# A change to a kernel

A Trainium2 kernel in raw Bass. Each change is traced through the code before it is run; then its result is given, and at the end why.

## The inputs

The reference program's inputs, by name, type and shape:

~~~text
x: float32 [4, 512, 512]
ctx_2048: float32 [4, 512, 512]
L0_ffn_Wr: float32 [512, 8]
L0_ffn_Wg: float32 [8, 512, 512]
L0_ffn_Wu: float32 [8, 512, 512]
L0_ffn_Wd: float32 [8, 512, 512]
~~~

## The kernel

This version passes the check below. Parts that the changes do not touch are left out, as marked.

~~~python
from contextlib import ExitStack
import concourse.bass as bass
from concourse import mybir
F32 = mybir.dt.float32
F32R = mybir.dt.float32r
BF16 = mybir.dt.bfloat16
I32 = mybir.dt.int32
U32 = mybir.dt.uint32
ALU = mybir.AluOpType
ACT = mybir.ActivationFunctionType
AX_X = mybir.AxisListType.X
ds = bass.ds
P = 128
B, S, D = 4, 512, 512
E, F, TOPK = 8, 512, 2
KC = D // P
TB = S // P
NT = B * TB
LN_EPS = 1e-5
FP8_MAX, ACT_EPS, W_EPS = 448.0, 1e-4, 1e-6
CAP = B * S + P
ZROW = E * CAP
NTILE = (TOPK * B * S + E * (P - 1)) // P
T_PAR, T_WREADY, T_ROW, T_PAD, T_FREE, T_END = 0, 40, 80, 120, 128, 136
EXP_MASK = 0x7F800000
MIN_NORMAL = 2.0 ** -6
ROUND_AT = 1.5 * 2.0 ** 20
class Chain:
    def __init__(self, eng, sem, per, i):
        self.eng, self.sem, self.per, self.start, self.n = eng, sem, per, i * per, 0
    def add(self, ins):
        ins.then_inc(self.sem, 1)
        self.n += 1
    def sync(self):
        self.eng.wait_ge(self.sem, self.start + self.n)
    def sync_alone(self, wait_alone):
        wait_alone(self.eng, self.sem, self.start + self.n)
    def link(self, ins):
        self.add(ins)
        self.sync()
    def close(self):
        assert self.n == self.per, (self.n, self.per)
def xattn_moe(nc, x, ctx_in, Wr, Wg, Wu, Wd, out):
    with ExitStack() as ctx:
        def sb(name, shape, dt):
            return ctx.enter_context(nc.sbuf_tensor(name, shape, dt))
        def sem(name):
            return ctx.enter_context(nc.semaphore(name))
        x1 = sb("x1", [P, NT, D], F32)
        wsplit = sb("wsplit", [P, 2, 3, 2, KC, F], F32R)
# ... lines 51 to 62 stand in the diff
        ones = sb("ones", [P, P], BF16)
        iot = sb("iot", [P, 64], I32)
        alti = sb("alti", [P, E], I32)
# ... lines 66 to 68 left out
        cape = sb("cape", [P, E], F32)
        eps = sb("eps", [P, 1], F32)
        stats = sb("stats", [P, 2, TB, 6], F32)
        mv = sb("mv", [P, 2, TB, 2], F32)
        sd = sb("sd", [P, 2, TB], F32)
        rstd = sb("rstd", [P, 2, TB], F32)
        nmr = sb("nmr", [P, 2, TB], F32)
        NB = TB * KC
        xmax = sb("xmax", [P, NB], F32)
        xsc = sb("xsc", [P, NB], F32)
        xinv = sb("xinv", [P, NB], F32)
        cmaxp = sb("cmaxp", [P, NB], F32)
        cmax = sb("cmax", [P, NB], F32)
        csc = sb("csc", [P, NB], F32)
        cinv = sb("cinv", [P, NB], F32)
# ... lines 84 to 98 left out
        yrow_i = sb("yrow_i", [P, NT, 2], I32)
        wmix = sb("wmix", [P, 2, NT], F32)
        count = sb("count", [P, 4, E], F32)
        tabf = sb("tabf", [P, T_END], F32)
# ... lines 103 to 121 stand in the diff
        x_rows = x.rearrange("b s d -> (b s) d")
        out_rows = out.rearrange("b s d -> (b s) d")
        weights = (Wg, Wu, Wd)
# ... lines 125 to 131 stand in the diff
        cT_formed, cT_high, cT_low = sem("cT_formed"), sem("cT_high"), sem("cT_low")
        xT_formed, xT_high, xT_low = sem("xT_formed"), sem("xT_high"), sem("xT_low")
        attn_done, x1_ready = sem("attn_done"), sem("x1_ready")
        ln2_var, ln2_sd, ln2_ready, y2_ready = sem("ln2_var"), sem("ln2_sd"), sem("ln2_ready"), sem("y2_ready")
        yT_formed, yT_ready, logits_done = sem("yT_formed"), sem("yT_ready"), sem("logits_done")
        chosen, ranks_done, slots_ready = sem("chosen"), sem("ranks_done"), sem("slots_ready")
# ... lines 138 to 144 stand in the diff
        hT_formed, hT_high, hT_low = sem("hT_formed"), sem("hT_high"), sem("hT_low")
        tiles_done, yt_ready, yt_stored = sem("tiles_done"), sem("yt_ready"), sem("yt_stored")
        exp_in, exp_done, mix_ready = sem("exp_in"), sem("exp_done"), sem("mix_ready")
        fetched = [sem(f"fetched{s}") for s in range(TB)]
        mixed, row_ready, out_stored = sem("mixed"), sem("row_ready"), sem("out_stored")
        waited = sem("waited")
        dve_q, dve_a, dve_r, dve_t, dve_m = (sem(n) for n in ("dve_q", "dve_a", "dve_r", "dve_t", "dve_m"))
        def wait_alone(eng, sem_, value):
            eng.wait_ge(sem_, value)
            eng.sem_inc(waited, 1)
        block = ctx.enter_context(nc.Block())
        @block.sync
        def _(sp):
            def load_x(b):
                sp.dma_start(x1[:, TB * b:TB * b + TB, :],
                             x_rows[S * b:S * b + S, :].rearrange("(t p) d -> p t d", p=P)).then_inc(x_loaded, 16)
            def load_ctx(b):
                sp.dma_start(ctxq[:, :, :], ctx_in[b].rearrange("(t p) d -> p t d", p=P)).then_inc(ctx_loaded, 16)
            load_ctx(0)
            load_x(0)
            sp.dma_start(wr[:, :, :], Wr.rearrange("(k p) e -> p k e", p=P)).then_inc(wr_loaded, 16)
            for b in range(1, B):
                sp.wait_ge(x_loaded, 16 * b)
                load_x(b)
            for b in range(1, B):
                sp.wait_ge(cT_formed, TB * b)
# ... lines 171 to 181 stand in the diff
                sp.dma_start(rows, grouped[ds(row, P), :]).then_inc(rows_loaded, 16)
            def store_result(t):
                sp.wait_ge(yt_ready, t + 1)
                sp.dma_start(results[ds(t * P, P), :], yt).then_inc(yt_stored, 16)
            load_rows(0)
            sp.wait_ge(rT_formed, 1)
            load_rows(1)
            sp.wait_ge(rT_formed, 2)
            load_rows(2)
            with sp.Fori(1, NTILE - 2) as t:
                sp.wait_ge(rT_formed, t + 2)
# ... lines 193 to 196 left out
            with sp.Fori(0, NT) as i:
                sp.wait_ge(row_ready, i + 1)
                sp.dma_start(out_rows[ds(i * P, P), :],
                             x1[:, ds(i, 1), :].rearrange("p a d -> p (a d)")).then_inc(out_stored, 16)
            sp.wait_ge(out_stored, 16 * NT)
        @block.gpsimd
        def _(pool):
            nc.gpsimd.memset(ident[:, :], 0.0).then_inc(pool_set, 1)
# ... lines 205 to 213 left out
            def load_weights(e, m, stage):
                src = weights[m][ds(e, 1)].rearrange("a (k p) f -> p (a k) f", p=P)
                pool.dma_start(wraw[:, stage, :, :], src).then_inc(w_loaded[stage], 16)
# ... lines 217 to 223 stand in the diff
                if last is None:
                    wait_alone(pool, w_split, count_before + 2)
                else:
                    wait_alone(pool, w_ready, last)
            def ctx_max(b):
# ... lines 229 to 270 stand in the diff
            split_weights(1, 1, 0, 2, 7, None)
            load_weights(2, 0, 0)
            split_weights(2, 1, 1, 2, 9, 2)
            load_weights(2, 1, 1)
            pool.wait_ge(table_ready, 1)
# ... lines 276 to 294 left out
            pool.wait_ge(yt_stored, 16 * NTILE)
# ... lines 296 to 300 left out
            for i in range(NT):
                if i >= TB:
                    pool.wait_ge(row_ready, i - TB + 1)
# ... lines 304 to 370 stand in the diff
                nc.scalar.activation(sg, ps_g[:, :], ACT.Silu).then_inc(silu_done, 1)
            def high_hid(t):
                act.wait_ge(hT_formed, t + 1)
                nc.scalar.activation(hT[:, 0, :, :], ps_hT[:, :].rearrange("p (k c) -> p k c", c=P),
                                     ACT.Copy).then_inc(hT_high, 1)
            def result(t, first=False):
# ... lines 377 to 379 left out
                nc.scalar.activation(yt, ps_y[:, :], ACT.Copy).then_inc(yt_ready, 1)
# ... lines 381 to 399 left out
        def _(dve):
# ... lines 401 to 411 left out
            c.close()
            c.sync()
            V.memset(small[:, 1, :], 0.0).then_inc(consts_ready, 1)
            def tiles(ap):
# ... lines 416 to 508 stand in the diff
                r.sync()
                src = rl
                for n in range(2):
                    r.link(V.tensor_reduce(top[:, n, :], src[:, :, :], AX_X, ALU.max))
                    r.link(V.tensor_tensor(eq[:, :, :], src[:, :, :], tiles(top[:, n, :]), ALU.is_equal))
                    r.link(V.tensor_tensor(eq[:, :, :], eq[:, :, :], experts(rev[:, :]), ALU.mult))
                    r.link(V.tensor_reduce(pick[:, n, :], eq[:, :, :], AX_X, ALU.max))
                    r.link(V.tensor_tensor(oh[:, n, :, :], experts(rev[:, :]), tiles(pick[:, n, :]), ALU.is_equal))
                    if n == 0:
                        r.link(V.scalar_tensor_tensor(rl2[:, :, :], oh[:, 0, :, :], -3.0e38, rl[:, :, :], ALU.mult, ALU.add))
                        src = rl2
                r.link(V.tensor_tensor(selb[:, :, :], oh[:, 0, :, :], oh[:, 1, :, :], ALU.add))
                for j in range(TB):
                    last = V.tensor_tensor(cum[:, j + 1, :], cum[:, j, :], selb[:, j, :], ALU.add)
# ... lines 523 to 528 stand in the diff
                r.add(V.tensor_copy(m_all[:, ds(TB * b, TB)], top[:, 0, :]))
                dve.wait_ge(ranks_done, b + 1)
                r.link(V.tensor_tensor(place[:, :, :], ps_small[:, TB * E:2 * TB * E].rearrange("p (t e) -> p t e", e=E),
                                       experts(cape[:, :]), ALU.add))
                for n in range(2):
                    r.link(V.tensor_tensor(eq[:, :, :], oh[:, n, :, :], place[:, :, :], ALU.mult))
                    r.link(V.tensor_reduce(slot[:, :, n], eq[:, :, :], AX_X, ALU.add))
                r.add(V.tensor_copy(slot_all[:, ds(TB * b, TB), :], slot[:, :, :]))
                if not (isinstance(b, int) and b == 0):
# ... lines 538 to 560 stand in the diff
            t.link(V.tensor_reduce(n_tiles, over, AX_X, ALU.add))
            t.link(V.tensor_copy(upto[:, 0:1], n_tiles[:, 0:1]))
# ... lines 563 to 573 left out
            t.link(V.tensor_scalar(rowc, rowc, float(P), None, ALU.mult))
            t.link(V.scalar_tensor_tensor(rowc, tabf[:, T_WREADY:T_WREADY + NTILE], float(CAP), rowc, ALU.mult, ALU.add))
            t.link(V.tensor_scalar(tabf[:, T_WREADY:T_WREADY + NTILE], tabf[:, T_WREADY:T_WREADY + NTILE], 1.0, None, ALU.add))
            idle = le[:, :, E - 1]
# ... lines 578 to 588 stand in the diff
            m.link(V.scalar_tensor_tensor(base, base, float(P), cape[:, :], ALU.mult, ALU.subtract))
            m.link(V.tensor_tensor(ohm, oh_all[:, :, :, :].rearrange("p a t e -> p (a t) e"), experts(base, 2 * NT), ALU.mult))
            m.link(V.tensor_reduce(small[:, 0:2, :].rearrange("p a t -> p (a t)"), ohm, AX_X, ALU.add))
            m.link(V.tensor_tensor(slot_all[:, :, :], slot_all[:, :, :], small[:, 0:2, :].rearrange("p a t -> p t a"), ALU.add))
            m.link(V.tensor_copy(yrow_i[:, :, :], slot_all[:, :, :]))
            V.tensor_tensor(expo, lg_all[:, :, :], m_all[:, :].unsqueeze(2).broadcast_to([P, NT, E]),
                            ALU.subtract).then_inc(exp_in, 1)
# ... lines 596 to 603 left out
            m.link(V.reciprocal(small[:, 3, :], small[:, 3, :]))
            V.tensor_tensor(wmix[:, :, :], wmix[:, :, :], small[:, 3, :].unsqueeze(1).broadcast_to([P, 2, NT]),
# ... lines 606 to 613 stand in the diff
                V.tensor_tensor(hid, ps_u[:, :], sg, ALU.mult).then_inc(hid_ready, 1)
            def low_hid(t):
                dve.wait_ge(hT_high, t + 1)
                V.tensor_tensor(hT[:, 1, :, :], ps_hT[:, :].rearrange("p (k c) -> p k c", c=P),
                                hT[:, 0, :, :].bitcast(F32), ALU.subtract).then_inc(hT_low, 1)
# ... lines 619 to 628 left out
            def mix(i, s, nth):
                dve.wait_ge(fetched[s], 32 * (nth + 1))
                xi = x1[:, ds(i, 1), :].rearrange("p a d -> p (a d)")
                V.scalar_tensor_tensor(xi, ctxq[:, s, :], wmix[:, 0, ds(i, 1)], xi, ALU.mult, ALU.add).then_inc(mixed, 1)
                dve.wait_ge(mixed, i + 1)
                V.scalar_tensor_tensor(xi, xq[:, s, :], wmix[:, 1, ds(i, 1)], xi, ALU.mult, ALU.add).then_inc(row_ready, 1)
            dve.wait_ge(mix_ready, 1)
            with dve.Fori(0, NT // TB) as q:
                for s in range(TB):
# ... lines 638 to 687 stand in the diff
                pe.wait_ge(chosen, b + 1)
                nc.tensor.matmul(ps_small[:, TB * E:2 * TB * E], before[:, :], selb[:, :, :].rearrange("p t e -> p (t e)"),
                                 start=True, stop=False)
                nc.tensor.matmul(ps_small[:, TB * E:2 * TB * E], ones[:, :], cum[:, 0:TB, :].rearrange("p t e -> p (t e)"),
# ... lines 692 to 705 stand in the diff
                pe.wait_ge(rows_loaded, 16 * (t + 1))
                for k in range(KC):
                    last = nc.tensor.transpose(ps_rT[:, k * P:(k + 1) * P], rows[:, k * P:(k + 1) * P], ident[:, :])
# ... lines 709 to 711 left out
            def gate_up(t):
                slot_ = expert_of(t)
                ready = pe.value_load(tab[0:1, ds(T_WREADY + t, 1)], min_val=1, max_val=E)
                pe.wait_ge(w_ready, ready)
                pe.wait_ge(rT_low, t + 1)
                for m, bank in ((0, ps_g), (1, ps_u)):
# ... lines 718 to 724 stand in the diff
            def down(t, first=False):
                slot_ = expert_of(t)
# ... lines 727 to 730 left out
                for k in range(KC):
                    for hp, wp in ((0, 0), (0, 1), (1, 0)):
                        last = nc.tensor.matmul(ps_y[:, :], hT[:, hp, k, :], wsplit[:, ds(slot_, 1), 2, wp, k, :],
                                                start=(n == 0), stop=(n == 3 * KC - 1))
                        n += 1
                last.then_inc(tiles_done, 1)
            def turn_hid(t):
                pe.wait_ge(hid_ready, t + 1)
                for k in range(KC):
                    last = nc.tensor.transpose(ps_hT[:, k * P:(k + 1) * P], hid[:, k * P:(k + 1) * P], ident[:, :])
# ... lines 741 to 780 left out
~~~

## The check

Each version is built for the chip and then run in the instruction-level simulator with its race detector on. The run must end, and the outputs must be finite and agree with the reference within bounds. A version can fail by a data race, a semaphore race, a deadlock, NaN or inf, wrong values, a read of memory that it has not written, or a refusal by the build. The simulator fills memory that was never written with NaN and refuses most reads of bytes that still belong to an earlier tile.

## Change 1, to the kernel above

~~~diff
--- before.py
+++ after.py
@@ -51,12 +51,11 @@
         wraw = sb("wraw", [P, 2, KC, F], F32)
         ctxq = sb("ctxq", [P, TB, D], F32)
         xq = sb("xq", [P, TB, D], F32)
-        magx = sb("magx", [P, 2, 2 * D], F32)
-        magc = sb("magc", [P, 2, 2 * D], F32)
+        magx = sb("magx", [P, 2, D], F32)
+        magc = sb("magc", [P, 2, D], F32)
         y2 = sb("y2", [P, TB, D], F32)
-        y2T = sb("y2T", [P, KC, P], F32)
-        xT = sb("xT", [P, 2, 2, KC, P], F32R)
-        hT = sb("hT", [P, 2, KC, P], F32R)
+        y2T = sb("y2T", [P, 2, KC, P], F32)
+        xT = sb("xT", [P, TB, 2, KC, P], F32R)
         wr = sb("wr", [P, KC, E], F32)
         ident = sb("ident", [P, P], F32)
         before = sb("before", [P, P], BF16)
@@ -103,19 +102,19 @@
         tab = sb("tab", [P, T_END], I32)
         small = sb("small", [P, 4, NT], F32)
         cT = wsplit[:, 1, 0, :, :, :]
-        rows = magx[:, 0, 0:D]
-        hid = magx[:, 1, 0:F]
-        sg = magx[:, 1, F:2 * F]
-        yt = magc[:, 0, 0:D]
-        zero = magc[:, 0, D:2 * D]
-        le = magc[:, 1, 0:NTILE * E].rearrange("p (t e) -> p t e", e=E)
-        le2 = magc[:, 1, 512:512 + NTILE * E].rearrange("p (t e) -> p t e", e=E)
-        over = y2T[:, 0, :].rearrange("p (e j) -> p e j", j=NT)
-        ohm = y2T[:, 0:2, :].rearrange("p k c -> p (k c)").rearrange("p (a t e) -> p (a t) e", a=2, e=E)
-        expo = y2T[:, 2, :].rearrange("p (t e) -> p t e", e=E)
-        expo2 = y2T[:, 3, :].rearrange("p (t e) -> p t e", e=E)
+        rows, hid = magx[:, 0, :], magx[:, 1, :]
+        sg, yt = magc[:, 0, :], magc[:, 1, :]
+        rT, hT = xT[:, 0, :, :, :], xT[:, 1, :, :, :]
+        zero = xq[:, 0, :]
+        spare = ctxq[:, :, :].rearrange("p t d -> p (t d)")
+        le = spare[:, 0:NTILE * E].rearrange("p (t e) -> p t e", e=E)
+        le2 = spare[:, 512:512 + NTILE * E].rearrange("p (t e) -> p t e", e=E)
+        over = spare[:, 1024:1024 + E * NT].rearrange("p (e j) -> p e j", j=NT)
+        expo = spare[:, 1152:1152 + NT * E].rearrange("p (t e) -> p t e", e=E)
+        expo2 = spare[:, 1280:1280 + NT * E].rearrange("p (t e) -> p t e", e=E)
+        ohm = spare[:, 1408:1408 + 2 * NT * E].rearrange("p (a e) -> p a e", e=E)
         ps = [ctx.enter_context(nc.psum_tensor(f"ps{i}", [P, 512], F32)) for i in range(8)]
-        ps_cT, ps_xT, ps_at, ps_yT, ps_small = ps[0:2], ps[2:4], ps[4:6], ps[6], ps[7]
+        ps_T, ps_at, ps_yT, ps_small = ps[0:4], ps[4:6], (ps[6], ps[3]), ps[7]
         ps_g, ps_u, ps_y, ps_hT, ps_rT = ps[0], ps[1], ps[4], ps[5], ps[2]
         grouped = nc.dram_tensor("grouped", [ZROW + P, D], F32, kind="Internal").ap()
         results = nc.dram_tensor("results", [NTILE * P, D], F32, kind="Internal").ap()
@@ -125,7 +124,8 @@
         x_loaded, ctx_loaded, wr_loaded = sem("x_loaded"), sem("ctx_loaded"), sem("wr_loaded")
         masks_ready, consts_ready, pool_set = sem("masks_ready"), sem("consts_ready"), sem("pool_set")
         dve_const = sem("dve_const")
-        ctx_maxed, ctx_max_all = sem("ctx_maxed"), sem("ctx_max_all")
+        ctx_maxed, ctx_max_all, ctx_scaled = sem("ctx_maxed"), sem("ctx_max_all"), sem("ctx_scaled")
+        x_scaled, ctx_quant, x_quant = sem("x_scaled"), sem("ctx_quant"), sem("x_quant")
         ln1_var, ln1_sd, ln1_ready, ln1_done = sem("ln1_var"), sem("ln1_sd"), sem("ln1_ready"), sem("ln1_done")
         ctx_biased, ctx_rounded, ctx_ready = sem("ctx_biased"), sem("ctx_rounded"), sem("ctx_ready")
         x_biased, x_rounded, xq_ready = sem("x_biased"), sem("x_rounded"), sem("xq_ready")
@@ -138,7 +138,8 @@
         scattered = sem("scattered")
         w_loaded = [sem("w_loaded0"), sem("w_loaded1")]
         w_split, w_ready = sem("w_split"), sem("w_ready")
-        counts_done, table_ready, zero_ready = sem("counts_done"), sem("table_ready"), sem("zero_ready")
+        counts_done, pads_ready = sem("counts_done"), sem("pads_ready")
+        table_ready, zero_ready = sem("table_ready"), sem("zero_ready")
         padded, rows_loaded = sem("padded"), sem("rows_loaded")
         rT_formed, rT_high, rT_low = sem("rT_formed"), sem("rT_high"), sem("rT_low")
         up_done, silu_done, hid_ready = sem("up_done"), sem("silu_done"), sem("hid_ready")
@@ -171,11 +172,12 @@
                 load_ctx(b)
             sp.wait_ge(zero_ready, 1)
             sp.dma_start(grouped[ZROW:ZROW + P, :], zero).then_inc(padded, 16)
-            sp.wait_ge(table_ready, 1)
+            sp.wait_ge(pads_ready, 1)
             for e in range(E):
                 pad = sp.value_load(tab[0:1, T_PAD + e:T_PAD + e + 1], min_val=0, max_val=ZROW - P)
                 sp.dma_start(grouped[ds(pad, P), :], zero).then_inc(padded, 16)
             sp.wait_ge(padded, 16 * (E + 1))
+            sp.wait_ge(table_ready, 1)
             sp.wait_ge(scattered, 16 * 2 * NT)
             def load_rows(t):
                 row = sp.value_load(tab[0:1, ds(T_ROW + t, 1)], min_val=0, max_val=ZROW)
@@ -217,7 +219,7 @@
             def split_weights(m, slot_, stage, nth, count_before, last):
                 wait_alone(pool, w_loaded[stage], 16 * (nth + 1))
                 high, low = wsplit[:, slot_, m, 0, :, :], wsplit[:, slot_, m, 1, :, :]
-                nc.gpsimd.tensor_copy(high, wraw[:, stage, :, :]).then_inc(w_split, 1)
+                nc.gpsimd.tensor_scalar(high, wraw[:, stage, :, :], 1.0, 1.0, ALU.mult, ALU.mult).then_inc(w_split, 1)
                 pool.wait_ge(w_split, count_before + 1)
                 nc.gpsimd.tensor_tensor(low, wraw[:, stage, :, :], high.bitcast(F32),
                                         ALU.subtract).then_inc(w_split if last is None else w_ready, 1)
@@ -229,42 +231,48 @@
                 wait_alone(pool, ctx_maxed, b + 1)
                 nc.gpsimd.partition_all_reduce(cmax[:, :], cmaxp[:, :], P,
                                                bass.bass_isa.ReduceOp.max).then_inc(ctx_max_all, 1)
-            def round_off(b):
-                for h in range(2):
-                    pool.wait_ge(ctx_biased, 2 * b + h + 1)
-                    v = ctxq[:, 2 * h:2 * h + 2, :]
-                    nc.gpsimd.tensor_tensor(v, v, magc[:, h, :].rearrange("p (t d) -> p t d", d=D),
-                                            ALU.subtract).then_inc(ctx_rounded, 1)
-                for h in range(2):
-                    pool.wait_ge(x_biased, 2 * b + h + 1)
-                    v = xq[:, 2 * h:2 * h + 2, :]
-                    nc.gpsimd.tensor_tensor(v, v, magx[:, h, :].rearrange("p (t d) -> p t d", d=D),
-                                            ALU.subtract).then_inc(x_rounded, 1)
-            def scatter(b):
-                wait_alone(pool, slots_ready, b + 1)
-                for j in range(TB):
+            def quantise_x(b):
+                wait_alone(pool, x_scaled, b + 1)
+                for j in range(TB):
+                    for k in range(KC):
+                        v = xq[:, j, k * P:(k + 1) * P]
+                        last = nc.gpsimd.tensor_scalar(v, v, xinv[:, KC * j + k:KC * j + k + 1], 1.0, ALU.mult, ALU.mult)
+                    last.then_inc(x_quant, 1)
+            def round_off(b, j, buf, mag, biased, rounded):
+                pool.wait_ge(biased, TB * b + j + 1)
+                nc.gpsimd.tensor_tensor(buf[:, j, :], buf[:, j, :], mag[:, j % 2, :], ALU.subtract).then_inc(rounded, 1)
+            def scatter(b, tiles_):
+                if tiles_[0] == 0:
+                    wait_alone(pool, slots_ready, b + 1)
+                for j in tiles_:
                     for c in range(2):
                         nc.gpsimd.indirect_dma_start(
                             grouped[:, :], bass.IndirectOffsetOnAxis(ap=slot_i[:, j, c:c + 1], axis=0),
                             y2[:, j, :], None).then_inc(scattered, 16)
+            def ctx_and_x(b, routed=None):
+                ctx_max(b)
+                quantise_x(b)
+                for j in range(TB):
+                    round_off(b, j, ctxq, magc, ctx_biased, ctx_rounded)
+                for h in range(2):
+                    if routed is not None:
+                        scatter(routed, (2 * h, 2 * h + 1))
+                    for j in (2 * h, 2 * h + 1):
+                        round_off(b, j, xq, magx, x_biased, x_rounded)
             for m in range(2):
                 load_weights(0, m, m)
-            ctx_max(0)
-            round_off(0)
-            ctx_max(1)
-            round_off(1)
-            scatter(0)
             split_weights(0, 0, 0, 0, 0, None)
             load_weights(0, 2, 0)
+            ctx_and_x(0)
+            ctx_and_x(1)
             with pool.Fori(1, B - 1) as b:
-                ctx_max(b + 1)
-                round_off(b + 1)
-                scatter(b)
+                ctx_and_x(b + 1, b - 1)
+            scatter(B - 2, range(TB))
             split_weights(1, 0, 1, 0, 2, None)
             load_weights(1, 0, 1)
-            scatter(B - 1)
             split_weights(2, 0, 0, 1, 4, 1)
             load_weights(1, 1, 0)
+            scatter(B - 1, range(TB))
             pool.wait_ge(attn_done, NT)
             split_weights(0, 1, 1, 1, 5, None)
             load_weights(1, 2, 1)
@@ -304,67 +312,85 @@
                 fetch(i, i % TB)
         @block.scalar
         def _(act):
-            def ln1(b):
+            def ln1_deviation(b):
                 act.wait_ge(ln1_var, b + 1)
                 nc.scalar.activation(sd[:, 0, :], mv[:, 0, :, 1], ACT.Sqrt, bias=eps[:, :]).then_inc(ln1_sd, 1)
+            def ln1(b):
                 act.wait_ge(ln1_ready, b + 1)
+                if not (isinstance(b, int) and b == 0):
+                    act.wait_ge(xT_formed, TB * b)
                 for j in range(TB):
                     xj = x1[:, ds(TB * b + j, 1), :].rearrange("p a d -> p (a d)")
-                    nc.scalar.activation(xq[:, j, :], xj, ACT.Identity, bias=nmr[:, 0, j:j + 1],
-                                         scale=rstd[:, 0, j:j + 1]).then_inc(ln1_done, 1)
+                    last = nc.scalar.activation(xq[:, j, :], xj, ACT.Identity, bias=nmr[:, 0, j:j + 1],
+                                                scale=rstd[:, 0, j:j + 1])
+                last.then_inc(ln1_done, 1)
+            def scale_blocks(b, j, buf, factors, before_, count_before_, after_):
+                act.wait_ge(before_, count_before_)
+                for k in range(KC):
+                    v = buf[:, j, k * P:(k + 1) * P]
+                    last = nc.scalar.activation(v, v, ACT.Copy, scale=factors[:, KC * j + k:KC * j + k + 1])
+                last.then_inc(after_, 1)
+            def quantise_ctx(b, j):
+                scale_blocks(b, j, ctxq, cinv, ctx_scaled, b + 1, ctx_quant)
             def dequantise(b):
-                for buf, scales, rounded, ready in ((ctxq, csc, ctx_rounded, ctx_ready), (xq, xsc, x_rounded, xq_ready)):
-                    for j in range(TB):
-                        if j % 2 == 0:
-                            act.wait_ge(rounded, 2 * b + j // 2 + 1)
-                        for k in range(KC):
-                            v = buf[:, j, k * P:(k + 1) * P]
-                            nc.scalar.activation(v, v, ACT.Copy, scale=scales[:, KC * j + k:KC * j + k + 1]).then_inc(ready, 1)
-            def attention(b):
+                for j in range(TB):
+                    scale_blocks(b, j, ctxq, csc, ctx_rounded, TB * b + j + 1, ctx_ready)
+                for j in range(TB):
+                    scale_blocks(b, j, xq, xsc, x_rounded, TB * b + j + 1, xq_ready)
+            def high_parts(b):
                 for k in range(KC):
                     act.wait_ge(cT_formed, KC * b + k + 1)
-                    nc.scalar.activation(cT[:, 0, k, :], ps_cT[k % 2][:, :], ACT.Copy).then_inc(cT_high, 1)
+                    nc.scalar.activation(cT[:, 0, k, :], ps_T[k][:, :], ACT.Copy).then_inc(cT_high, 1)
                 for j in range(TB):
                     act.wait_ge(xT_formed, TB * b + j + 1)
-                    nc.scalar.activation(xT[:, j % 2, 0, :, :], ps_xT[j % 2][:, :].rearrange("p (k c) -> p k c", c=P),
+                    nc.scalar.activation(xT[:, j, 0, :, :], ps_T[j][:, :].rearrange("p (k c) -> p k c", c=P),
                                          ACT.Copy).then_inc(xT_high, 1)
-            def ln2(b):
+            def ln2(b, first=False):
                 act.wait_ge(ln2_var, b + 1)
                 nc.scalar.activation(sd[:, 1, :], mv[:, 1, :, 1], ACT.Sqrt, bias=eps[:, :]).then_inc(ln2_sd, 1)
                 act.wait_ge(ln2_ready, b + 1)
+                if not first:
+                    act.wait_ge(scattered, 32 * TB * b)
                 for j in range(TB):
                     xj = x1[:, ds(TB * b + j, 1), :].rearrange("p a d -> p (a d)")
                     nc.scalar.activation(y2[:, j, :], xj, ACT.Identity, bias=nmr[:, 1, j:j + 1],
                                          scale=rstd[:, 1, j:j + 1]).then_inc(y2_ready, 1)
-            def transposed_y2(b):
-                for j in range(TB):
-                    act.wait_ge(yT_formed, TB * b + j + 1)
-                    nc.scalar.activation(y2T[:, :, :], ps_yT[:, :].rearrange("p (k c) -> p k c", c=P),
-                                         ACT.Copy).then_inc(yT_ready, 1)
+            def transposed_y2(b, j):
+                act.wait_ge(yT_formed, TB * b + j + 1)
+                nc.scalar.activation(y2T[:, j % 2, :, :], ps_yT[j % 2][:, :].rearrange("p (k c) -> p k c", c=P),
+                                     ACT.Copy).then_inc(yT_ready, 1)
+            def batch(b, first=False):
+                ln1_deviation(b + 1)
+                high_parts(b)
+                ln1(b + 1)
+                for j in range(TB):
+                    if not first:
+                        transposed_y2(b - 1, j)
+                    if j >= 1:
+                        quantise_ctx(b + 1, j - 1)
+                quantise_ctx(b + 1, TB - 1)
+                dequantise(b + 1)
+                ln2(b, first)
             act.wait_ge(consts_ready, 1)
+            ln1_deviation(0)
             ln1(0)
+            for j in range(TB):
+                quantise_ctx(0, j)
             dequantise(0)
-            attention(0)
-            ln2(0)
-            ln1(1)
-            transposed_y2(0)
-            dequantise(1)
+            batch(0, True)
             with act.Fori(1, B - 1) as b:
-                attention(b)
-                act.wait_ge(scattered, 32 * TB * b)
-                ln2(b)
-                ln1(b + 1)
-                transposed_y2(b)
-                dequantise(b + 1)
-            attention(B - 1)
-            act.wait_ge(scattered, 32 * TB * (B - 1))
+                batch(b)
+            high_parts(B - 1)
+            for j in range(TB):
+                transposed_y2(B - 2, j)
             ln2(B - 1)
-            transposed_y2(B - 1)
+            for j in range(TB):
+                transposed_y2(B - 1, j)
             act.wait_ge(exp_in, 1)
             nc.scalar.activation(expo2, expo, ACT.Exp).then_inc(exp_done, 1)
             def high_rows(t):
                 act.wait_ge(rT_formed, t + 1)
-                nc.scalar.activation(xT[:, 0, 0, :, :], ps_rT[:, :].rearrange("p (k c) -> p k c", c=P),
+                nc.scalar.activation(rT[:, 0, :, :], ps_rT[:, :].rearrange("p (k c) -> p k c", c=P),
                                      ACT.Copy).then_inc(rT_high, 1)
             def silu(t):
                 act.wait_ge(up_done, 2 * t + 1)
@@ -416,93 +442,97 @@
                 return ap.unsqueeze(2).broadcast_to([P, TB, E])
             def experts(ap, n=TB):
                 return ap.unsqueeze(1).broadcast_to([P, n, E])
-            def blocks(ap):
-                return ap.unsqueeze(2).broadcast_to([P, NB, P])
-            def ln_stats(c, which, b, j):
-                xj = x1[:, ds(TB * b + j, 1), :].rearrange("p a d -> p (a d)")
-                c.add(V.bn_stats(stats[:, which, j, :], xj))
+            def row_tile(i):
+                return x1[:, ds(i, 1), :].rearrange("p a d -> p (a d)")
+            def block_max(out_, buf):
+                return V.tensor_reduce(out_[:, :], buf[:, :, :].rearrange("p t (k c) -> p (t k) c", c=P), AX_X, ALU.max,
+                                       apply_absolute_value=True)
+            def ln_aggregate(c, which, var_ready):
+                c.sync_alone(wait_alone)
+                for j in range(TB):
+                    last = V.bn_aggr(mv[:, which, j, :], stats[:, which, j, :])
+                    if j < TB - 1:
+                        c.add(last)
+                last.then_inc(var_ready, 1)
             def ln_scale(c, which, sd_sem, b, ready):
                 dve.wait_ge(sd_sem, b + 1)
                 c.link(V.reciprocal(rstd[:, which, :], sd[:, which, :]))
                 V.scalar_tensor_tensor(nmr[:, which, :], mv[:, which, :, 0], -1.0, rstd[:, which, :],
                                        ALU.mult, ALU.mult).then_inc(ready, 1)
-            def scales(c, maxima, scale, inv, floor):
+            def scales(c, maxima, scale, inv, floor, ready):
                 c.link(V.tensor_scalar(maxima[:, :], maxima[:, :], floor, None, ALU.max))
                 c.add(V.tensor_scalar(scale[:, :], maxima[:, :], 1.0 / FP8_MAX, None, ALU.mult))
                 c.link(V.reciprocal(inv[:, :], maxima[:, :]))
-                c.link(V.tensor_scalar(inv[:, :], inv[:, :], FP8_MAX, None, ALU.mult))
-            def quantise(c, buf, inv, mag, biased):
-                flat = buf[:, :, :].rearrange("p t (k c) -> p (t k) c", c=P)
-                c.link(V.tensor_tensor(flat, flat, blocks(inv[:, :]), ALU.mult))
-                for h in range(2):
-                    v = buf[:, 2 * h:2 * h + 2, :].rearrange("p t d -> p (t d)")
-                    m = mag[:, h, :]
-                    c.link(V.tensor_scalar(m.bitcast(U32), v.bitcast(U32), EXP_MASK, None, ALU.bitwise_and))
-                    c.link(V.tensor_scalar(m, m, MIN_NORMAL, ROUND_AT, ALU.max, ALU.mult))
-                    V.tensor_tensor(v, v, m, ALU.add).then_inc(biased, 1)
-            def quant_first(c, b):
+                V.tensor_scalar(inv[:, :], inv[:, :], FP8_MAX, None, ALU.mult).then_inc(ready, 1)
+            def ln1_stats(c, b):
+                wait_alone(dve, x_loaded, 16 * (b + 1))
+                for j in range(TB):
+                    c.add(V.bn_stats(stats[:, 0, j, :], row_tile(TB * b + j)))
+                ln_aggregate(c, 0, ln1_var)
+            def maxima(c, b):
                 dve.wait_ge(ctx_loaded, 16 * (b + 1))
-                V.tensor_reduce(cmaxp[:, :], ctxq[:, :, :].rearrange("p t (k c) -> p (t k) c", c=P), AX_X, ALU.max,
-                                apply_absolute_value=True).then_inc(ctx_maxed, 1)
-            def quant_rest(c, b):
-                wait_alone(dve, x_loaded, 16 * (b + 1))
-                for j in range(TB):
-                    ln_stats(c, 0, b, j)
-                c.sync_alone(wait_alone)
-                for j in range(TB):
-                    last = V.bn_aggr(mv[:, 0, j, :], stats[:, 0, j, :])
-                    if j < TB - 1:
-                        c.add(last)
-                last.then_inc(ln1_var, 1)
+                block_max(cmaxp, ctxq).then_inc(ctx_maxed, 1)
+                dve.wait_ge(ln1_done, b + 1)
+                c.link(block_max(xmax, xq))
+                scales(c, xmax, xsc, xinv, ACT_EPS, x_scaled)
                 dve.wait_ge(ctx_max_all, b + 1)
-                scales(c, cmax, csc, cinv, W_EPS)
-                quantise(c, ctxq, cinv, magc, ctx_biased)
-                ln_scale(c, 0, ln1_sd, b, ln1_ready)
-                dve.wait_ge(ln1_done, TB * (b + 1))
-                c.link(V.tensor_reduce(xmax[:, :], xq[:, :, :].rearrange("p t (k c) -> p (t k) c", c=P), AX_X, ALU.max,
-                                       apply_absolute_value=True))
-                scales(c, xmax, xsc, xinv, ACT_EPS)
-                quantise(c, xq, xinv, magx, x_biased)
-                c.close()
-            NQ = 4 + 3 + 4 + 5 + 1 + 1 + 4 + 5
+                scales(c, cmax, csc, cinv, W_EPS, ctx_scaled)
+            def to_grid(c, b, j, buf, mag, quantised, rounded, biased, first=False):
+                v, m = buf[:, j, :], mag[:, j % 2, :]
+                dve.wait_ge(quantised, TB * b + j + 1)
+                if not (first and j < 2):
+                    dve.wait_ge(rounded, TB * b + j - 1)
+                c.link(V.tensor_scalar(m.bitcast(U32), v.bitcast(U32), EXP_MASK, None, ALU.bitwise_and))
+                c.link(V.tensor_scalar(m, m, MIN_NORMAL, ROUND_AT, ALU.max, ALU.mult))
+                V.tensor_tensor(v, v, m, ALU.add).then_inc(biased, 1)
+            def ctx_to_grid(c, b, j, first=False):
+                to_grid(c, b, j, ctxq, magc, ctx_quant, ctx_rounded, ctx_biased, first)
+            def x_to_grid(c, b, j, first=False):
+                to_grid(c, b, j, xq, magx, x_quant, x_rounded, x_biased, first)
+            NQ = (4 + 3) + 1 + (1 + 3 + 3) + 2 * 2 * TB
             NA = 4 + 3 + 1
-            def attention(b, b_next):
-                a = Chain(dve, dve_a, NA, b)
+            def low_ctx(b):
                 for k in range(KC):
                     dve.wait_ge(cT_high, KC * b + k + 1)
-                    V.tensor_tensor(cT[:, 1, k, :], ps_cT[k % 2][:, :], cT[:, 0, k, :].bitcast(F32),
+                    V.tensor_tensor(cT[:, 1, k, :], ps_T[k][:, :], cT[:, 0, k, :].bitcast(F32),
                                     ALU.subtract).then_inc(cT_low, 1)
-                def low(j):
+            def low_x(b):
+                for j in range(TB):
                     dve.wait_ge(xT_high, TB * b + j + 1)
-                    V.tensor_tensor(xT[:, j % 2, 1, :, :], ps_xT[j % 2][:, :].rearrange("p (k c) -> p k c", c=P),
-                                    xT[:, j % 2, 0, :, :].bitcast(F32), ALU.subtract).then_inc(xT_low, 1)
-                def add(j):
-                    dve.wait_ge(attn_done, TB * b + j + 1)
-                    xj = x1[:, ds(TB * b + j, 1), :].rearrange("p a d -> p (a d)")
-                    V.tensor_tensor(xj, ps_at[j % 2][:, :], xj, ALU.add).then_inc(x1_ready, 1)
-                    wait_alone(dve, x1_ready, TB * b + j + 1)
-                    ln_stats(a, 1, b, j)
-                low(0)
-                for j in range(1, TB):
-                    low(j)
-                    add(j - 1)
-                add(TB - 1)
-                a.sync_alone(wait_alone)
-                for j in range(TB):
-                    last = V.bn_aggr(mv[:, 1, j, :], stats[:, 1, j, :])
-                    if j < TB - 1:
-                        a.add(last)
-                last.then_inc(ln2_var, 1)
-                c = None
-                if b_next is not None:
-                    c = Chain(dve, dve_q, NQ, b_next)
-                    quant_first(c, b_next)
+                    V.tensor_tensor(xT[:, j, 1, :, :], ps_T[j][:, :].rearrange("p (k c) -> p k c", c=P),
+                                    xT[:, j, 0, :, :].bitcast(F32), ALU.subtract).then_inc(xT_low, 1)
+            def add_attention(a, b, j):
+                dve.wait_ge(attn_done, TB * b + j + 1)
+                xj = row_tile(TB * b + j)
+                V.tensor_tensor(xj, ps_at[j % 2][:, :], xj, ALU.add).then_inc(x1_ready, 1)
+                wait_alone(dve, x1_ready, TB * b + j + 1)
+                a.add(V.bn_stats(stats[:, 1, j, :], xj))
+            def batch(b, first=False):
+                c = Chain(dve, dve_q, NQ, b + 1)
+                a = Chain(dve, dve_a, NA, b)
+                r = None if first else Chain(dve, dve_r, NR, b - 1)
+                ln1_stats(c, b + 1)
+                low_ctx(b)
+                ln_scale(c, 0, ln1_sd, b + 1, ln1_ready)
+                low_x(b)
+                maxima(c, b + 1)
+                ctx_to_grid(c, b + 1, 0)
+                ctx_to_grid(c, b + 1, 1)
+                if r:
+                    choose(r, b - 1)
+                ctx_to_grid(c, b + 1, 2)
+                ctx_to_grid(c, b + 1, 3)
+                if r:
+                    give_slots(r, b - 1)
+                for j in range(TB):
+                    add_attention(a, b, j)
+                    x_to_grid(c, b + 1, j)
+                ln_aggregate(a, 1, ln2_var)
                 ln_scale(a, 1, ln2_sd, b, ln2_ready)
+                c.close()
                 a.close()
-                return c
             NR = 27
-            def route(b):
-                r = Chain(dve, dve_r, NR, b)
+            def choose(r, b):
                 dve.wait_ge(logits_done, b + 1)
                 r.add(V.tensor_copy(rl[:, :, :], ps_small[:, 0:TB * E].rearrange("p (t e) -> p t e", e=E)))
                 r.add(V.tensor_copy(cum[:, 0, :], cum[:, TB, :]))
@@ -523,6 +553,7 @@
                     if j < TB - 1:
                         r.link(last)
                 last.then_inc(chosen, 1)
+            def give_slots(r, b):
                 for n in range(2):
                     r.add(V.tensor_copy(oh_all[:, n, ds(TB * b, TB), :], oh[:, n, :, :]))
                 r.add(V.tensor_copy(lg_all[:, ds(TB * b, TB), :], rl[:, :, :]))
@@ -538,23 +569,40 @@
                     dve.wait_ge(scattered, 32 * TB * b)
                 V.tensor_copy(slot_i[:, :, :], slot[:, :, :]).then_inc(slots_ready, 1)
                 r.close()
-            def first_quant():
-                c = Chain(dve, dve_q, NQ, 0)
-                quant_first(c, 0)
-                quant_rest(c, 0)
-            first_quant()
-            quant_rest(attention(0, 1), 1)
-            route(0)
+            c = Chain(dve, dve_q, NQ, 0)
+            ln1_stats(c, 0)
+            ln_scale(c, 0, ln1_sd, 0, ln1_ready)
+            maxima(c, 0)
+            for j in range(TB):
+                ctx_to_grid(c, 0, j, True)
+            for j in range(TB):
+                x_to_grid(c, 0, j, True)
+            c.close()
+            batch(0, True)
             with dve.Fori(1, B - 1) as b:
-                quant_rest(attention(b, b + 1), b + 1)
-                route(b)
-            attention(B - 1, None)
+                batch(b)
+            a = Chain(dve, dve_a, NA, B - 1)
+            low_ctx(B - 1)
+            low_x(B - 1)
+            r = Chain(dve, dve_r, NR, B - 2)
+            choose(r, B - 2)
+            add_attention(a, B - 1, 0)
+            give_slots(r, B - 2)
+            for j in range(1, TB):
+                add_attention(a, B - 1, j)
+            ln_aggregate(a, 1, ln2_var)
+            ln_scale(a, 1, ln2_sd, B - 1, ln2_ready)
+            a.close()
             V.memset(zero, 0.0).then_inc(zero_ready, 1)
-            route(B - 1)
+            r = Chain(dve, dve_r, NR, B - 1)
+            choose(r, B - 1)
+            give_slots(r, B - 1)
             n_rows, n_tiles, upto, base = (count[:, i, :] for i in range(4))
             t = Chain(dve, dve_t, 31, 0)
             dve.wait_ge(counts_done, 1)
             t.link(V.tensor_copy(n_rows, ps_small[:, 0:E]))
+            t.link(V.tensor_tensor(tabf[:, T_PAD:T_PAD + E], n_rows, cape[:, :], ALU.add))
+            V.tensor_copy(tab[:, T_PAD:T_PAD + E], tabf[:, T_PAD:T_PAD + E]).then_inc(pads_ready, 1)
             t.link(V.tensor_scalar(tabf[:, 0:NT], io[:, 0:NT], float(P), None, ALU.mult))
             t.link(V.tensor_tensor(over, n_rows.unsqueeze(2).broadcast_to([P, E, NT]),
                                    tabf[:, 0:NT].unsqueeze(1).broadcast_to([P, E, NT]), ALU.is_gt))
@@ -578,11 +626,10 @@
             t.link(V.tensor_scalar(le2[:, :, 0], rowc, -1.0, float(ZROW), ALU.mult, ALU.add))
             t.link(V.tensor_tensor(le2[:, :, 0], le2[:, :, 0], idle, ALU.mult))
             t.link(V.tensor_tensor(rowc, rowc, le2[:, :, 0], ALU.add))
-            t.link(V.tensor_tensor(tabf[:, T_PAD:T_PAD + E], n_rows, cape[:, :], ALU.add))
             t.link(V.tensor_scalar(tabf[:, T_FREE:T_FREE + E], upto, 1.0, None, ALU.add))
             for lo, n in ((T_PAR, NTILE), (T_WREADY, NTILE), (T_ROW, NTILE)):
                 t.link(V.tensor_copy(tab[:, lo:lo + n], tabf[:, lo:lo + n]))
-            V.tensor_copy(tab[:, T_PAD:T_END], tabf[:, T_PAD:T_END]).then_inc(table_ready, 1)
+            V.tensor_copy(tab[:, T_FREE:T_END], tabf[:, T_FREE:T_END]).then_inc(table_ready, 1)
             t.link(V.tensor_tensor(base, upto, n_tiles, ALU.subtract))
             t.close()
             m = Chain(dve, dve_m, 14, 0)
@@ -606,8 +653,8 @@
                             ALU.mult).then_inc(mix_ready, 1)
             def low_rows(t):
                 dve.wait_ge(rT_high, t + 1)
-                V.tensor_tensor(xT[:, 0, 1, :, :], ps_rT[:, :].rearrange("p (k c) -> p k c", c=P),
-                                xT[:, 0, 0, :, :].bitcast(F32), ALU.subtract).then_inc(rT_low, 1)
+                V.tensor_tensor(rT[:, 1, :, :], ps_rT[:, :].rearrange("p (k c) -> p k c", c=P),
+                                rT[:, 0, :, :].bitcast(F32), ALU.subtract).then_inc(rT_low, 1)
             def gate(t):
                 dve.wait_ge(up_done, 2 * t + 2)
                 dve.wait_ge(silu_done, t + 1)
@@ -638,50 +685,49 @@
                     mix(TB * q + s, s, q)
         @block.tensor
         def _(pe):
-            def attention(b, first=False):
-                pe.wait_ge(ctx_ready, NB * (b + 1))
+            def transposes(b, first=False):
                 for k in range(KC):
-                    if not (first and k < 2):
-                        pe.wait_ge(cT_low, KC * b + k - 1)
+                    pe.wait_ge(ctx_ready, TB * (b + 1))
+                    if not first:
+                        pe.wait_ge(xT_low, TB * b)
                     for j in range(TB):
-                        last = nc.tensor.transpose(ps_cT[k % 2][:, j * P:(j + 1) * P], ctxq[:, j, k * P:(k + 1) * P],
+                        last = nc.tensor.transpose(ps_T[k][:, j * P:(j + 1) * P], ctxq[:, j, k * P:(k + 1) * P],
                                                    ident[:, :])
                     last.then_inc(cT_formed, 1)
-                def turn(j):
-                    pe.wait_ge(xq_ready, NB * b + KC * (j + 1))
-                    if not (first and j < 2):
-                        pe.wait_ge(xT_low, TB * b + j - 1)
+                for j in range(TB):
+                    pe.wait_ge(xq_ready, TB * b + j + 1)
+                    pe.wait_ge(cT_low, KC * b + j + 1)
                     for k in range(KC):
-                        last = nc.tensor.transpose(ps_xT[j % 2][:, k * P:(k + 1) * P], xq[:, j, k * P:(k + 1) * P],
+                        last = nc.tensor.transpose(ps_T[j][:, k * P:(k + 1) * P], xq[:, j, k * P:(k + 1) * P],
                                                    ident[:, :])
                     last.then_inc(xT_formed, 1)
+            def attention(b, j, first=False):
+                pe.wait_ge(xT_low, TB * b + j + 1)
+                if not (first and j < 2):
+                    pe.wait_ge(x1_ready, TB * b + j - 1)
+                n = 0
+                for k in range(KC):
+                    for xp, cp in ((0, 0), (0, 1), (1, 0)):
+                        last = nc.tensor.matmul(ps_at[j % 2][:, :], xT[:, j, xp, k, :], cT[:, cp, k, :],
+                                                start=(n == 0), stop=(n == 3 * KC - 1))
+                        n += 1
+                last.then_inc(attn_done, 1)
+            def router(b, turned):
+                def turn(j):
+                    pe.wait_ge(y2_ready, TB * b + j + 1)
+                    if j == 1:
+                        pe.wait_ge(xT_low, TB * (turned + 1))
+                    for k in range(KC):
+                        last = nc.tensor.transpose(ps_yT[j % 2][:, k * P:(k + 1) * P], y2[:, j, k * P:(k + 1) * P],
+                                                   ident[:, :])
+                    last.then_inc(yT_formed, 1)
                 turn(0)
                 for j in range(TB):
                     if j + 1 < TB:
                         turn(j + 1)
-                    if j == 0:
-                        pe.wait_ge(cT_low, KC * (b + 1))
-                    pe.wait_ge(xT_low, TB * b + j + 1)
-                    if not (first and j < 2):
-                        pe.wait_ge(x1_ready, TB * b + j - 1)
-                    n = 0
-                    for k in range(KC):
-                        for xp, cp in ((0, 0), (0, 1), (1, 0)):
-                            last = nc.tensor.matmul(ps_at[j % 2][:, :], xT[:, j % 2, xp, k, :], cT[:, cp, k, :],
-                                                    start=(n == 0), stop=(n == 3 * KC - 1))
-                            n += 1
-                    last.then_inc(attn_done, 1)
-            def router(b, first=False):
-                for j in range(TB):
-                    pe.wait_ge(y2_ready, TB * b + j + 1)
-                    if not (first and j == 0):
-                        pe.wait_ge(yT_ready, TB * b + j)
-                    for k in range(KC):
-                        last = nc.tensor.transpose(ps_yT[:, k * P:(k + 1) * P], y2[:, j, k * P:(k + 1) * P], ident[:, :])
-                    last.then_inc(yT_formed, 1)
                     pe.wait_ge(yT_ready, TB * b + j + 1)
                     for k in range(KC):
-                        last = nc.tensor.matmul(ps_small[:, j * E:(j + 1) * E], y2T[:, k, :], wr[:, k, :],
+                        last = nc.tensor.matmul(ps_small[:, j * E:(j + 1) * E], y2T[:, j % 2, k, :], wr[:, k, :],
                                                 start=(k == 0), stop=(k == KC - 1))
                 last.then_inc(logits_done, 1)
             def ranks(b):
@@ -692,14 +738,26 @@
                                  start=False, stop=True).then_inc(ranks_done, 1)
             pe.wait_ge(masks_ready, 2)
             pe.wait_ge(wr_loaded, 16)
-            attention(0, True)
-            router(0, True)
+            transposes(0, True)
+            for j in range(TB):
+                attention(0, j, True)
+            transposes(1)
+            router(0, 1)
+            attention(1, 0)
             ranks(0)
-            with pe.Fori(1, B) as b:
-                attention(b)
-                pe.wait_ge(slots_ready, b)
-                router(b)
-                ranks(b)
+            for j in range(1, TB):
+                attention(1, j)
+            with pe.Fori(2, B) as b:
+                transposes(b)
+                pe.wait_ge(slots_ready, b - 1)
+                router(b - 1, b)
+                attention(b, 0)
+                ranks(b - 1)
+                for j in range(1, TB):
+                    attention(b, j)
+            pe.wait_ge(slots_ready, B - 1)
+            router(B - 1, B - 1)
+            ranks(B - 1)
             pe.wait_ge(slots_ready, B)
             nc.tensor.matmul(ps_small[:, 0:E], ones[:, :], cum[:, TB, :], start=True, stop=True).then_inc(counts_done, 1)
             def turn_rows(t):
@@ -718,7 +776,7 @@
                     n = 0
                     for k in range(KC):
                         for xp, wp in ((0, 0), (0, 1), (1, 0)):
-                            last = nc.tensor.matmul(bank[:, :], xT[:, 0, xp, k, :], wsplit[:, ds(slot_, 1), m, wp, k, :],
+                            last = nc.tensor.matmul(bank[:, :], rT[:, xp, k, :], wsplit[:, ds(slot_, 1), m, wp, k, :],
                                                     start=(n == 0), stop=(n == 3 * KC - 1))
                             n += 1
                     last.then_inc(up_done, 1)
~~~

### Trace

1. Hunks in order.
- Buffers: `magx`, `magc` are halved; `y2T` gets 2 slots; `xT` gets TB=4 slots; the separate `hT` is dropped.
- Aliases: `rows`/`hid` in `magx`, `sg`/`yt` in `magc`, `rT`/`hT` in `xT[:,0]`/`xT[:,1]`, `zero` in `xq[:,0]`, table scratch in `ctxq`. `ps_T`=ps[0:4], `ps_yT`=(ps[6], ps[3]).
- Semaphores: `ctx_scaled`, `x_scaled`, `ctx_quant`, `x_quant`, `pads_ready`.
- SP: pads wait `pads_ready`, then `table_ready`.
- Pool: `tensor_scalar` split, `quantise_x`, per-tile `round_off`, halved scatters.
- ACT, DVE, PE: reordered batches with routing one batch late.
- Table: T_PAD is written early.

2. Space and views. `magx` and `magc` lose 4096 bytes each, `hT` 4096; `y2T` gains 2048, `xT` 8192. The net is -2048 bytes, so it fits. NTILE = (4096+1016)//128 = 39. In `spare`: `le` 0..312, `le2` 512..824, `over` 1024..1152, `expo` to 1280, `expo2` to 1408, `ohm` to 1664, below 2048. No overlap.

3. Operand legality. `quantise_x` and the weight split use SBUF operands only, so GpSimd touches no PSUM. ACT writes `cT`/`xT` from PSUM as before. Both `ps_yT` banks are whole banks. Nothing is refused here.

4. Chain counts. `c`: 4+3 in `ln1_stats`/`ln_aggregate`, 1 in `ln_scale`, 1+3+3 in `maxima`, 2 in each of 8 `to_grid` calls: 31 = NQ. `a`: 4+3+1 = 8 = NA. `choose` plus `give_slots` hold the old 27 unchanged. `t`: one T_PAD link moved, the new T_PAD copy signals `pads_ready` outside the chain, so 31 stands.

5. Quantisation, b=0. DVE signals `ctx_maxed` 1, waits `ln1_done` 1, signals `x_scaled` 1, waits `ctx_max_all` 1, then `ctx_scaled`. Pool runs `ctx_max(0)` first, then `quantise_x(0)`, which matches. ACT `quantise_ctx(0,j)` raises `ctx_quant` to j+1; DVE `to_grid` follows.
Is a mag half reused early? Tile 2 waits `rounded` >= 1, and tile 0 of b=1 waits >= 3, the count after tile 2 of b=0. Closed by `dve.wait_ge(rounded, TB * b + j - 1)`.

6. Only the last instruction of a group now signals `ln1_done`, `ctx_quant`, `ctx_ready`, `x_quant`. Does that cover the earlier ones? The Trainium skill states ScalarE's queue is strict FIFO. For GpSimd it warns that cores drift apart, but each core takes instructions in order and an instruction completes only when all eight are done; core k serves its own partitions throughout these elementwise calls. So the last completion implies the earlier ones on every core.

7. Scale vectors. Could DVE overwrite `xsc`/`csc` of batch b while ACT `dequantise(b)` reads them? `maxima(b+1)` waits `ln1_done` b+2, and ACT issues `ln1(b+1)` after `dequantise(b)`. `csc` comes after that wait too. `xinv` was consumed before `x_quant` reached TB*(b+1), which `x_to_grid` awaited. `rstd`/`nmr` for LN1 are rewritten after `ln1_done` b+1. Closed.

8. `ps_T` banks. Context transposes wait `xT_low` TB*b; x transposes wait `cT_low` KC*b+j+1. ACT reads first, DVE after `cT_high`/`xT_high`, PE after the low part. One bank has one engine at a time. For `xT` and `cT`, ACT writes batch b after `cT_formed`/`xT_formed` of b, and PE issues `transposes(b)` after all of `attention(b-1)`; matmuls complete in program order.

9. ps[3] as `ps_yT[1]`. `router(0,1)` runs after `transposes(1)`; `turn(1)` waits `xT_low` 8, so DVE has finished tile 3 of batch 1. In the other direction, the router waits `yT_ready` 4 before its last matmuls, and `transposes(2)` comes later. `turn(2)` reuses ps[6] after `yT_ready` 1. `y2T[0]` is rewritten after `yT_formed` 3, issued after tile 0's matmuls. The last `router(B-1,B-1)` waits `xT_low` 16, which is reached.

10. Deadlock in b=0. DVE: `ln1_stats(1)`, `low_ctx(0)`, `ln_scale(1)`, `low_x(0)`, `maxima(1)`. ACT: deviation(1), `high_parts(0)`, `ln1(1)` waiting `xT_formed` 4. `low_ctx` lets PE turn x, and `ln_scale` needs only `ln1_sd` 2. ACT `dequantise(1)` needs x round-offs, fed by DVE before its `ln2_sd` wait. No cycle.

11. b=1. ACT alternates `transposed_y2(0,j)` with `quantise_ctx(2,j-1)`. DVE does two context tiles, then `choose(0)` waits `logits_done` 1, which needs ACT up to `transposed_y2(0,3)`; the last DVE signal that this needs is `ctx_scaled` 3. `give_slots(0)` waits `ranks_done` 1; PE first does `attention(1,0)`, needing `xT_low` 5 and `x1_ready` 3, both met. Is Pool's scatter ahead of x rounding a cycle? It waits `slots_ready` 1, which DVE signals before any `x_to_grid(2,j)`; tile 2 then needs `x_rounded` 9, following the first scatter half. ACT `ln2(1)` waits `scattered` 128 = 8 DMAs × 16. All reachable.

12. Last batches. Pool's loop gives `ctx_and_x(2,0)` and `(3,1)`, then `scatter(2)` and `scatter(3)`. PE loop b=2,3 waits `slots_ready` 1, 2; after it 3 and 4. DVE `give_slots(2)` needs `ranks_done` 3 after `attention(3,0)`. `add_attention(3,0)` lies between and needs only that attention. `ln2(3)` waits `scattered` 384, from `scatter(2)`, ahead of the weight splits. `slot_i` is rewritten only after `scattered` 32*TB*b; `ps_small` only after the previous `slots_ready`.

13. Aliases after routing. `zero` is written after `low_x(3)`, so `xT_formed` 16 is past and `xq[:,0]` is free. `ctxq` scratch follows `cT_formed` 16. Would later fetches overwrite `expo2` or `zero`? Pool fetches after `yt_stored` 16*NTILE; each result depends on `hid_ready` from DVE, issued after the `m` chain's waits, and `load_rows` follows `padded`. `rT`/`hT` are written after PE's later transposes, hence after attention. `sg` and `yt` use separate halves, `rows` and `hid` too.

14. Pads. `n_rows` and T_PAD are linked before the copy to `tab`, and SP reads columns 120..127 after `pads_ready`. The later copy writes only 128..135. `load_rows` still waits `table_ready`. Pad rows start past each expert's real rows, and SP still waits all scatters before loading.

15. Weight split. `split_weights(0,0,...)` moves first but writes slot 0; `cT` is slot 1, still guarded by `attn_done` NT. Counts 0, 2, 4, 5, 7, 9 keep their order. Multiplying by 1.0 twice keeps the values, and the low part takes any rounding remainder.

16. No step left a fault. The riskiest access is PE's write of ps[3] as `ps_yT[1]`, closed by `pe.wait_ge(xT_low, TB * (turned + 1))`; next is the scatter inside x rounding, closed by `give_slots` preceding `x_to_grid`. The forecast is a pass, with residual risk in left-out lines.

Verdict before the run: it passes the check (chance of passing: 82 in 100).

### Result

The version passed the check.

## Why change 1 passed

A near version failed with a data race:

~~~text
PsumBankConflict: PSUM bank conflict (core 0): Activation READ(ps3) and the earlier PE WRITE(ps3) both use PSUM bank 3, partitions 0-31, and nothing orders them: the earlier instruction is PE instruction #120 and engine Activation is only synchronized with PE instructions through #112.
Prior Instruction I-2529 :  PE Matmult out=[dt.float32@ps3_set+384:[[512, 128], [1, 128]]] in=[dt.float32@ident_set:[[128, 128], [1, 128]], dt.float32@y2_set+896:[[2048, 128], [1, 128]]] start_tensor_calc=True stop_tensor_calc=True is_transpose=True tile_size=(128, 128) tile_position=(0, 0)  update:S[yT_formed]++1
[cut]
~~~

From that version to this one:

~~~diff
--- before.py
+++ after.py
@@ -713,9 +713,9 @@
                         n += 1
                 last.then_inc(attn_done, 1)
-            def router(b):
+            def router(b, turned):
                 def turn(j):
                     pe.wait_ge(y2_ready, TB * b + j + 1)
                     if j == 1:
-                        pe.wait_ge(xT_low, TB * (b + 1))
+                        pe.wait_ge(xT_low, TB * (turned + 1))
                     for k in range(KC):
                         last = nc.tensor.transpose(ps_yT[j % 2][:, k * P:(k + 1) * P], y2[:, j, k * P:(k + 1) * P],
@@ -743,5 +743,5 @@
                 attention(0, j, True)
             transposes(1)
-            router(0)
+            router(0, 1)
             attention(1, 0)
             ranks(0)
@@ -751,5 +751,5 @@
                 transposes(b)
                 pe.wait_ge(slots_ready, b - 1)
-                router(b - 1)
+                router(b - 1, b)
                 attention(b, 0)
                 ranks(b - 1)
@@ -757,5 +757,5 @@
                     attention(b, j)
             pe.wait_ge(slots_ready, B - 1)
-            router(B - 1)
+            router(B - 1, B - 1)
             ranks(B - 1)
             pe.wait_ge(slots_ready, B)
~~~

The riskiest point is bank `ps[3]`. It is both `ps_T[3]`, filled by `transposes`, and `ps_yT[1]`, filled by the router's `turn(1)`. The router now runs one batch late: `router(0, 1)` follows `transposes(1)`. The bank's last users at that moment are therefore batch 1's `high_parts` on ACT and `low_x` on DVE. `pe.wait_ge(xT_low, TB * (turned + 1))` demands 8 there, which `low_x(1)` reaches only after ACT's high part of tile 3. Calls `router(b - 1, b)` and `router(B - 1, B - 1)` follow the same rule.

The near version waited for `TB * (b + 1)` with the router's own batch: 4, already met by batch 0. Its message names the PE transpose into `ps3_set+384` from `y2_set+896`, which is tile 1, block 3. PE instructions count 32 for `transposes(0)`, 48 for attention and 32 for `transposes(1)`, giving 112; two turns add 8, giving #120. ACT synchronized through #112 is therefore likely reading tile 3 in `high_parts(1)`.

The deciding rule comes from the message: two engines used one bank with nothing ordering them. The Trainium skill's PSUM page likewise says that TensorE writing and ScalarE reading one bank and quadrant together collide.

On a chip. No chip run of this version is shown, and a pass in the simulator leaves that open.

The trace in hindsight. The forecast was right. Step 9 decided it: "`turn(1)` waits `xT_low` 8" is 4 × (1 + 1), the value that the near version lacked, and step 16 named that access as the riskiest. Recounted and confirmed: net space of -2048 bytes, NQ 31, NA 8, NR 27, w_split counts 0 to 9, `scattered` 128 and 384. Step 13 rests partly on left-out lines for the fetches and result stage; the pass settles that doubt for the simulator, as it does the deadlock questions of steps 10 to 12.

To carry over. When a stage is delayed by a batch and borrows a PSUM bank from another stage, compute the wait's value from the batch that last filled the bank in issue order, not from the delayed stage's own batch.
